# A change to a kernel

A Trainium2 kernel in Tile for eight cores. Each change is traced through the code before it is run; then its result is given, and at the end why.

## The inputs

From the reference program:

~~~python
kernel_name = 'mk_prb_d1_jaxref_r4_fc8c6e'
_drawn_inputs = setup_float32
def setup_float32(seed: int=0):
    np.random.seed(seed)
    _w = jnp.asarray
    def _L0_attn_setup():
        import jax, jax.numpy as jnp
        import numpy as np
        H = 16
        D_IN = 512
        D_H = D_IN // H
        key = jax.random.key(0)
        k1, k2, k3 = jax.random.split(key, 3)
        b, L = (2, 512)
        x = jax.random.normal(k1, (b, L, D_IN), dtype=jnp.float32)
        W_qkv = jax.random.normal(k2, (3 * D_IN, D_IN), dtype=jnp.float32) * D_IN ** (-0.5)
        W_o = jax.random.normal(k3, (D_IN, D_IN), dtype=jnp.float32) * D_IN ** (-0.5)
        return {'x': x, 'W_qkv': W_qkv, 'W_o': W_o}
    _L0_attn_in = _L0_attn_setup()
    def _L0_ffn_setup():
        import jax, jax.numpy as jnp
        import numpy as np
        EPS = 1e-06
        Q_B = 128.0
        def layer_norm(x):
            mean = jnp.mean(x, axis=-1, keepdims=True)
            var = jnp.var(x, axis=-1, keepdims=True)
            return (x - mean) / jnp.sqrt(var + EPS)
        def absmax_quant(x):
            gamma = jnp.max(jnp.abs(x), axis=-1, keepdims=True)
            x_hat = jnp.clip(x * Q_B / gamma, -Q_B + EPS, Q_B - EPS)
            return x_hat * gamma / Q_B
        def ternarize_weights(w):
            gamma = jnp.mean(jnp.abs(w))
            return jnp.sign(jnp.round(w / (gamma + EPS))) * gamma
        def bitlinear(x, w):
            xn = layer_norm(x)
            x_hat = xn + jax.lax.stop_gradient(absmax_quant(xn) - xn)
            w_hat = w + jax.lax.stop_gradient(ternarize_weights(w) - w)
            return jnp.einsum('bsd,od->bso', x_hat, w_hat)
        key = jax.random.key(0)
        k1, k2, k3 = jax.random.split(key, 3)
        B, S, D = (4, 512, 512)
        x = jax.random.normal(k1, (B, S, D), dtype=jnp.float32)
        w_fc = jax.random.normal(k2, (4 * D, D), dtype=jnp.float32) / np.sqrt(D)
        w_proj = jax.random.normal(k3, (D, 4 * D), dtype=jnp.float32) / np.sqrt(4 * D)
        return {'x': x, 'w_fc': w_fc, 'w_proj': w_proj}
    _L0_ffn_in = _L0_ffn_setup()
    _d = {'L0_attn_x': _L0_attn_in['x'], 'L0_attn_W_qkv': _L0_attn_in['W_qkv'], 'L0_attn_W_o': _L0_attn_in['W_o'], 'L0_ffn_w_fc': _L0_ffn_in['w_fc'], 'L0_ffn_w_proj': _L0_ffn_in['w_proj']}
    _x0 = _d['L0_attn_x']
    _d['L0_attn_x'] = jax.random.normal(jax.random.fold_in(jax.random.key(0), 1), (8, 1024, 512), dtype=_x0.dtype)
    del _x0
    return _d
def setup_float32(seed=0):
    import zlib
    import numpy as np
    out = dict(_drawn_inputs(seed))
    spreads = {}
    factors = {}
    for name, (base, spread) in spreads.items():
        noise = np.random.default_rng([zlib.crc32(name.encode()), seed]).standard_normal(out[name].shape)
        drawn = base * np.exp(spread * noise) if base else spread * noise
        out[name] = jnp.asarray(drawn.astype(out[name].dtype))
    for name, factor in factors.items():
        out[name] = (out[name] * factor).astype(out[name].dtype)
    return out
def setup_inputs():
    return {k: jnp.asarray(v).astype(jnp.bfloat16) for k, v in setup_float32(0).items()}
~~~

## The kernel

This version passes the check below.

~~~python
from contextlib import ExitStack
from concourse import bass, mybir
from concourse.libnrt import get_dma_mask_from_physical
from concourse.masks import make_identity
from concourse.replica_groups import CoreAddress, logical_to_physical_core_id
F32, BF16 = mybir.dt.float32, mybir.dt.bfloat16
AF, ALU, AX = mybir.ActivationFunctionType, mybir.AluOpType, mybir.AxisListType
ET = mybir.EngineType
ALL8 = [list(range(8))]
CORES = ("core_a", "core_b", "hbm")
def input_shard_spec():
    return {
        "L0_attn_x": (CORES, None, None),
        "L0_ffn_w_fc": (CORES, None),
        "L0_ffn_w_proj": (None, CORES),
    }
def route(arm, src, dst):
    base = arm.logical - arm.logical % 8
    s = logical_to_physical_core_id(base + src, arm.node_id_4)
    d = logical_to_physical_core_id(base + dst, arm.node_id_4)
    a = CoreAddress.from_physical(d)
    return a.pnc, a.rid, get_dma_mask_from_physical(s, d)
def kernel(tc, ins, outs):
    nc = tc.nc
    x, wqkv, wo = ins["L0_attn_x"], ins["L0_attn_W_qkv"], ins["L0_attn_W_o"]
    wfc, wproj, out = ins["L0_ffn_w_fc"], ins["L0_ffn_w_proj"], outs[0]
    S32 = 32 ** -0.5
    with (
        ExitStack() as stack,
        tc.sbuf_pool(name="per", bufs=1) as per,
        tc.sbuf_pool(name="ov", bufs=1) as ov,
        tc.sbuf_pool(name="wk", bufs=2) as wk,
        tc.psum_pool(name="ps", bufs=1) as ps,
        tc.psum_pool(name="pm", bufs=1) as pm,
        tc.tile_pool(name="dr", bufs=1, space=bass.MemoryType.DRAM) as dr,
        tc.manual_schedule(engines={ET.PE, ET.Activation, ET.DVE, ET.Pool, ET.SP}),
    ):
        x_sb = per.tile([128, 2, 4, 512], BF16, name="x_sb")
        xnT = per.tile([128, 4, 1024], BF16, name="xnT")
        s2b = per.tile([128, 1024], F32, name="s2b")
        woT = per.tile([128, 4, 512], BF16, name="woT")
        wfcA = per.tile([128, 8, 1024], BF16, name="wfcA")
        wpA = per.tile([128, 8, 1024], BF16, name="wpA")
        KT = per.tile([128, 12 * 342], BF16, name="KT")
        V33 = per.tile([128, 32, 4, 33], BF16, name="V33")
        O = per.tile([128, 8, 512], BF16, name="O")
        ident = per.tile([128, 128], BF16, name="ident")
        ones_b = per.tile([128, 128], BF16, name="ones_b")
        ones_f = per.tile([128, 128], F32, name="ones_f")
        mv = per.tile([128, 8, 2], F32, name="mv")
        r1 = per.tile([128, 8], F32, name="r1")
        nmr1 = per.tile([128, 8], F32, name="nmr1")
        s2 = per.tile([128, 8], F32, name="s2")
        s2p = per.tile([128, 2, 8], BF16, name="s2p")
        tmp8 = per.tile([128, 8], F32, name="tmp8")
        part = per.tile([128, 2], F32, name="part")
        partA = per.tile([128, 8, 2], F32, name="partA")
        psm = per.tile([128, 2], F32, name="psm")
        ngam = per.tile([128, 2], F32, name="ngam")
        thr = per.tile([128, 2], F32, name="thr")
        nthr = per.tile([128, 2], F32, name="nthr")
        eps5 = per.tile([128, 1], F32, name="eps5")
        m2 = per.tile([128, 4, 2], F32, name="m2")
        bq = per.tile([128, 4], F32, name="bq")
        negC = per.tile([128, 4], F32, name="negC")
        blk = per.tile([128, 4], BF16, name="blk")
        eps6 = per.tile([128, 1], F32, name="eps6")
        flag_i = per.tile([128, 1], mybir.dt.int32, name="flag_i")
        Rb = per.tile([128, 512], F32, name="Rb")
        off = [0]
        def early(shape, name, at=None):
            n = 2
            for s in shape[1:]:
                n *= s
            if at is not None:
                return ov.tile(shape, BF16, name=name, offset=at)
            t = ov.tile(shape, BF16, name=name, offset=off[0])
            off[0] += (n + 31) // 32 * 32
            return t
        wraw = early([128, 12, 512], "wraw")
        wT = early([128, 4, 1536], "wT")
        woraw = early([128, 4, 512], "woraw")
        wfraw = early([128, 2, 512], "wfraw")
        wpraw = early([128, 4, 256], "wpraw")
        QN = early([128, 12 * 342], "QN")
        Vc = early([128, 32, 128], "Vc")
        sqs = early([128, 2, 1024], "sq")
        vsb2 = [early([114, 1536], f"vsb{i}") for i in range(2)]
        wfT = early([128, 4, 256], "wfT", 0)
        wpT = early([128, 2, 512], "wpT", 2048)
        wfq = early([128, 1024], "wfq", 59424)
        wpq = early([128, 1024], "wpq", 61472)
        dg = early([128, 2, 8, 128], "dg", 8192)
        xr = x[0].rearrange("(jh p a) d -> jh p a d", jh=2, a=4)
        wr = wqkv.rearrange("(et p) d -> p et d", p=128)
        nc.sync.dma_start(out=x_sb[:, 0, 0:2], in_=xr[0, :, 0:2])
        nc.scalar.dma_start(out=x_sb[:, 0, 2:4], in_=xr[0, :, 2:4])
        nc.sync.dma_start(out=wraw[:, 0:4], in_=wr[:, 0:4])
        nc.scalar.dma_start(out=wraw[:, 4:8], in_=wr[:, 4:8])
        nc.sync.dma_start(out=wraw[:, 8:12], in_=wr[:, 8:12])
        nc.sync.dma_start(out=x_sb[:, 1], in_=xr[1])
        nc.sync.dma_start(out=wfraw[:], in_=wfc.rearrange("(k p) d -> p k d", p=128))
        nc.sync.dma_start(out=wpraw[:], in_=wproj.rearrange("(k p) f -> p k f", p=128))
        nc.sync.dma_start(out=woraw[:], in_=wo.rearrange("(k p) d -> p k d", p=128))
        nc.scalar.preload_act_table_set("natural_log_exp_and_others")
        make_identity(nc, ident[:])
        nc.vector.memset(ones_b[:], 1.0)
        nc.vector.memset(ones_f[:], 1.0)
        nc.vector.memset(eps5[:], 1e-5)
        nc.vector.memset(blk[:], 0.0)
        for b in range(4):
            nc.vector.memset(blk[32 * b : 32 * b + 32, b : b + 1], 1.0)
        nc.vector.memset(eps6[:], 1e-6)
        nc.vector.memset(V33[:, :, :, 32:33], 1.0)
        early_ps = [True]
        mi_n, s_n, s_bufs = [0], [0], [3]
        def big(shape=(128, 2, 512), dt=F32, name="s"):
            s_n[0] += 1
            return ps.tile(list(shape), dt, name=name, offset=4096 * (s_n[0] % s_bufs[0]))
        def mi(shape, dt, name):
            if early_ps[0]:
                mi_n[0] += 1
                k = mi_n[0] % 8
                if k < 6:
                    return ps.tile(shape, dt, name=name, offset=2048 * k)
                return pm.tile(shape, dt, name=name, tag=("ma", "mb")[k - 6], bufs=1)
            mi_n[0] += 1
            return pm.tile(shape, dt, name=name, tag=("ma", "mb")[mi_n[0] % 2], bufs=1)
        def mm(o, l, r, st, sp):
            nc.tensor.matmul(o, lhsT=l, rhs=r, start=st, stop=sp)
        def copy(eng, o, i):
            if eng is nc.scalar:
                nc.scalar.activation(o, i, AF.Copy)
            else:
                eng.tensor_copy(o, i)
        xn_tiles = {}
        def ln_stats(jh, a0):
            c = slice(4 * jh + a0, 4 * jh + a0 + 2)
            sts = [wk.tile([128, 6], F32, name="bst") for _ in range(2)]
            for i in range(2):
                nc.vector.bn_stats(sts[i][:], x_sb[:, jh, a0 + i])
            for i in range(2):
                nc.vector.bn_aggr(mv[:, 4 * jh + a0 + i], sts[i][:])
        def ln_rs(jh, a0):
            c = slice(4 * jh + a0, 4 * jh + a0 + 2)
            nc.scalar.activation(tmp8[:, c], mv[:, c, 1], AF.Ln, bias=eps5[:])
            nc.scalar.activation(r1[:, c], tmp8[:, c], AF.Exp, scale=-0.5)
        def ln_nmr(jh, a0):
            c = slice(4 * jh + a0, 4 * jh + a0 + 2)
            nc.vector.scalar_tensor_tensor(nmr1[:, c], mv[:, c, 0], -1.0, r1[:, c], ALU.mult, ALU.mult)
        def ln_apply(jh, a, eng):
            t = 4 * jh + a
            xn = wk.tile([128, 512], BF16, name="xn", bufs=4)
            if eng is nc.scalar:
                nc.scalar.activation(xn[:], x_sb[:, jh, a], AF.Identity, scale=r1[:, t : t + 1], bias=nmr1[:, t : t + 1])
            else:
                eng.tensor_scalar(xn[:], x_sb[:, jh, a], r1[:, t : t + 1], nmr1[:, t : t + 1], ALU.mult, ALU.add)
            xn_tiles[jh, a] = xn
        def ln2():
            nc.vector.tensor_tensor(s2[:], r1[:], r1[:], ALU.mult)
            nc.vector.tensor_tensor(s2[:], s2[:], mv[:, :, 1], ALU.mult)
            nc.scalar.activation(s2[:], s2[:], AF.Ln, bias=eps6[:])
            nc.scalar.activation(s2[:], s2[:], AF.Exp, scale=-0.5)
        def ln2b():
            nc.vector.tensor_copy(s2p[:, 0], s2[:])
            nc.vector.tensor_tensor(s2p[:, 1], s2[:], s2p[:, 0], ALU.subtract)
        def diag(k):
            i, c = k // 2, slice(4 * (k % 2), 4 * (k % 2) + 4)
            nc.vector.tensor_tensor(dg[:, i, c], ident[:].unsqueeze(1).to_broadcast([128, 4, 128]),
                                    s2p[:, i, c].unsqueeze(2).to_broadcast([128, 4, 128]), ALU.mult)
        def s2bc(jh):
            p = mi([128, 4, 128], F32, "pmb")
            for i in range(2):
                mm(p[:], ones_b[:], dg[:, i, 4 * jh : 4 * jh + 4], i == 0, i == 1)
            nc.vector.tensor_copy(s2b[:].rearrange("q (jh p a) -> q jh a p", jh=2, a=4)[:, jh], p[:])
        def xT(jh, a0, dst, engs, pool=None):
            p = mi([128, 2, 4, 128], BF16, "pmt")
            for i in range(2):
                for dc in range(4):
                    nc.tensor.transpose(p[:, i, dc], xn_tiles[jh, a0 + i][:, dc * 128 : dc * 128 + 128], ident[:])
            d = dst[:].rearrange("q dc (jh p a) -> q jh a dc p", jh=2, a=4)
            for i in range(2):
                copy(engs[i], d[:, jh, a0 + i], p[:, i])
        def wtrans(et0, eng):
            p = mi([128, 2, 4, 128], BF16, "pmw")
            for i in range(2):
                for dc in range(4):
                    nc.tensor.transpose(p[:, i, dc], wraw[:, et0 + i, dc * 128 : dc * 128 + 128], ident[:])
            copy(eng, wT[:].rearrange("q dc (et e) -> q et dc e", e=128)[:, et0 : et0 + 2], p[:])
        bounds = [0, 86, 171, 257, 342]
        qk_eng = [0]
        def qkproj(ch, et0, engs):
            t0, t1 = bounds[ch], bounds[ch + 1]
            n = t1 - t0
            p = mi([128, 2, 2, 86], F32, "pmq")
            for qk in range(2):
                for e in range(2):
                    for dc in range(4):
                        b = 341 * qk
                        mm(p[:, qk, e, :n], wT[:, dc, (et0 + e) * 128 : (et0 + e) * 128 + 128],
                           xnT[:, dc, b + t0 : b + t1], dc == 0, dc == 3)
            for qk, dst in ((0, QN), (1, KT)):
                d = dst[:].rearrange("q (t e) -> q e t", e=12)[:, et0 : et0 + 2, t0:t1]
                copy(engs[qk], d, p[:, qk, :, :n])
        def norms(ch):
            sq = sqs
            nm = wk.tile([128, 2], F32, name="nm", bufs=1)
            dq = wk.tile([128, 2, 128], BF16, name="dq", bufs=1)
            def n1():
                q, k = QN[:, 1024 * ch : 1024 * ch + 1024], KT[:, 4 + 1024 * ch : 1028 + 1024 * ch]
                nc.vector.tensor_tensor(sq[:, 0], q, q, ALU.mult)
                nc.vector.tensor_tensor(sq[:, 1], k, k, ALU.mult)
            def n2():
                p = mi([128, 2, 8, 4], F32, "pmn")
                for i in range(2):
                    for t in range(8):
                        mm(p[:, i, t], sq[:, i, 128 * t : 128 * t + 128], blk[:], True, True)
                nc.vector.tensor_reduce(nm[:], p[:].rearrange("p i t b -> p i (t b)"), AX.X, ALU.max)
                for i in range(2):
                    nc.vector.tensor_scalar(dq[:, i], ident[:], nm[:, i : i + 1], None, ALU.mult)
            def n3():
                p = mi([128, 2, 128], F32, "pmd")
                mm(p[:], ones_b[:], dq[:], True, True)
                nc.vector.tensor_reduce(m2[:, ch], p[:], AX.X, ALU.max)
                e = bq[:, ch : ch + 1]
                nc.vector.tensor_scalar(e, m2[:, ch, 0:1], m2[:, ch, 1:2], 1e-30, ALU.mult, ALU.add)
                nc.scalar.activation(e, e, AF.Ln)
                nc.scalar.activation(e, e, AF.Exp, scale=0.5)
            def n4():
                e = bq[:, ch : ch + 1]
                nc.vector.tensor_scalar(e, e, -1.02 * S32, 70.0, ALU.mult, ALU.add)
                nc.vector.tensor_scalar(negC[:, ch : ch + 1], e, 0.0, None, ALU.min)
                ready.add(ch)
                ksum(ch)
            return n1, n2, n3, n4
        def ksum(ch):
            k = KT[:, 4 + 1024 * ch : 1028 + 1024 * ch].rearrange("q (h j) -> q h j", h=4)
            t = wk.tile([128, 512], F32, name="u", bufs=4)[:].rearrange("q (h j) -> q h j", h=4)
            nc.gpsimd.tensor_tensor(t, k[:, :, 0:128], k[:, :, 128:256], ALU.add)
            n = 64
            while n:
                o = t[:, :, 0:n] if n > 1 else ks[:, 4 * ch : 4 * ch + 4].unsqueeze(2)
                nc.gpsimd.tensor_tensor(o, t[:, :, 0:n], t[:, :, n : 2 * n], ALU.add)
                n //= 2
        def safety():
            def s1():
                nc.vector.tensor_reduce(r32, ident[:].rearrange("p (g m) -> p m g", g=4), AX.X, ALU.add)
            def s2_():
                p = mi([32, 16], F32, "pmk")
                mm(p[:], r32, ks, True, True)
                nc.vector.tensor_copy(kq, p[:])
                nc.vector.tensor_tensor(kq, kq, kq, ALU.mult)
            def s3():
                p = mi([128, 4, 4], F32, "pml")
                mm(p[:], ones_f[0:32], kq, True, True)
                nc.vector.tensor_reduce(kk[:], p[:], AX.X, ALU.max)
                nc.vector.tensor_tensor(kk[:], kk[:], m2[:, :, 0], ALU.mult)
                nc.vector.tensor_scalar(kk[:], kk[:], 1e-30, None, ALU.add)
                nc.scalar.activation(kk[:], kk[:], AF.Ln)
                nc.scalar.activation(kk[:], kk[:], AF.Exp, scale=0.5)
            def s4():
                nc.vector.scalar_tensor_tensor(kk[:], kk[:], 1.03 * S32 / 1024, negC[:], ALU.mult, ALU.subtract)
                nc.vector.tensor_reduce(flag, kk[:], AX.X, ALU.max)
                nc.vector.tensor_scalar(flag, flag, 70.0, None, ALU.is_gt)
            def s5():
                with tc.collective(replica_groups=ALL8, shared_outs=[flags], sems=1) as cc:
                    (rv,) = cc.sems
                    inc = cc.remote_dma_broadcast_einops(flags, flag, remote_sem=rv, repeat="R p f -> S p R f")
                    cc.wait_inc(rv, inc, acquire=[flags])
            def s6():
                nc.vector.tensor_reduce(flag_i[:], flags.rearrange("p r f -> p f r"), AX.X, ALU.max)
            def s7():
                nonlocal unsafe
                unsafe = nc.values_load(flag_i[0:1, 0:1], min_val=0, max_val=1)
            return s1, s2_, s3, s4, s5, s6, s7
        unsafe = None
        r32, kq, ks = Rb[:, 0:32], Rb[0:32, 32:48], Rb[:, 64:80]
        kk, flag, flags = bq, psm[:, 0:1], partA[:].rearrange("p r f -> p (r f)")[:, 0:8].unsqueeze(2)
        ready = set()
        qd = {}
        QR = {}
        def qstore(ch):
            t = dr.tile([128, 1024], BF16, name=f"qd{ch}")
            nc.sync.dma_start(out=t[:], in_=QN[:, 1024 * ch : 1024 * ch + 1024])
            qd[ch] = t
        def qload(ch, qc):
            t = per.tile([128, 2, 1024], BF16, name="QR", bufs=4)
            src = qd[ch][:].rearrange("(a d) j -> d a j", a=4)
            for rg in range(4):
                nc.sync.dma_start(out=t[32 * rg : 32 * rg + 32], in_=src[:, 2 * qc : 2 * qc + 2])
            QR[ch, qc] = t
        vd = dr.tile([342, 1536], BF16, name="vd")
        vsbs = {}
        def vproj(vt, ec, eng=None):
            if ec == 0:
                vsbs[vt] = vsb2[vt % 2]
            p = mi([114, 512], F32, "pmv")
            tk = 682 + 114 * vt
            for dc in range(4):
                mm(p[:], xnT[:, dc, tk : tk + 114], wT[:, dc, ec * 512 : ec * 512 + 512], dc == 0, dc == 3)
            copy(eng or nc.vector, vsbs[vt][:, ec * 512 : ec * 512 + 512], p[:])
            if ec == 2:
                nc.sync.dma_start(out=vd[114 * vt : 114 * vt + 114], in_=vsbs[vt][:])
                h0, h1 = ((0, 10), (10, 20), (20, 32))[vt]
                vf = vd[:].flatten()[1024 : 1024 + 16384 * 32].rearrange("(hh p e) -> p hh e", p=128, e=128)
                nc.sync.dma_start(out=Vc[:, h0:h1], in_=vf[:, h0:h1])
                nc.gpsimd.tensor_copy(V33[:, h0:h1, :, 0:32], Vc[:, h0:h1].rearrange("q h (b d) -> q h b d", b=4))
        Pt = {}
        def step(segs):
            P = per.tile([128, 4, 512], BF16, name="P", bufs=6)
            w = 512 // len(segs)
            h0 = segs[0][1]
            for pair in range(2):
                s = big()
                for n, (c, h, half) in enumerate(segs):
                    q = QR[h // 4, min(c, 1)]
                    jq = 256 * (h % 4) + (128 if c == 3 else 0)
                    j = 4 + 256 * h + 128 * half
                    for i in range(2):
                        b = 2 * pair + i
                        sl = slice(32 * b, 32 * b + 32)
                        rhs = q[sl, :, jq : jq + 256] if c == 0 else q[sl, (0, 0, 1, 1)[c], jq : jq + w]
                        mm(s[:, i, n * w : n * w + w], KT[sl, j : j + 128], rhs, True, True)
                nc.scalar.activation(P[:, 2 * pair : 2 * pair + 2], s[:], AF.Exp, scale=S32, bias=negC[:, h0 // 4 : h0 // 4 + 1])
            for n, (c, h, half) in enumerate(segs):
                Pt[c, h, half] = (P, n * w, w)
        tiles_of = {0: (0, 1, 2, 3), 1: (4, 5), 2: (6,), 3: (7,)}
        def pv(c, hs):
            ts = tiles_of[c]
            p = mi([128, 4, 33], F32, "pmo")
            n = 0
            for h in hs:
                for i in range(len(ts)):
                    for half in range(2):
                        P, o, w = Pt[c, h, half]
                        for b in range(4):
                            mm(p[:, n], P[:, b, o + 128 * i : o + 128 * i + 128], V33[:, 2 * h + half, b],
                               half == 0 and b == 0, half == 1 and b == 3)
                    n += 1
            rl = wk.tile([128, 4, 1], F32, name="rl")
            nc.vector.reciprocal(rl[:, :n], p[:, :n, 32:33])
            if len(hs) == 1:
                o, q, l = O[:, ts[0] : ts[0] + n, 32 * hs[0] : 32 * hs[0] + 32], p[:, :n, 0:32], rl[:, :n]
            else:
                o = O[:, ts[0], 32 * hs[0] : 32 * hs[0] + 32 * n].rearrange("q (h d) -> q h d", h=n)
                q, l = p[:, :n, 0:32], rl[:, :n]
            nc.vector.tensor_tensor(o, q, l.to_broadcast([128, n, 32]), ALU.mult)
        hT = None
        def ffn1(ft, t2):
            r, k = ft // 2, ft % 2
            p = mi([128, 512], F32, "pmf")
            for dc in range(4):
                mm(p[:], wfcA[:, r, dc * 256 + 128 * k : dc * 256 + 128 * k + 128], xnT[:, dc, 512 * t2 : 512 * t2 + 512], dc == 0, dc == 3)
            nc.vector.tensor_tensor(hT[:, t2, ft], p[:], s2b[:, 512 * t2 : 512 * t2 + 512], ALU.mult)
        AA, VV = (nc.scalar, nc.scalar), (nc.vector, nc.vector)
        S_, V_ = nc.scalar, nc.vector
        p = mi([128, 128], F32, "warm")
        for _ in range(44):
            mm(p[:], ones_b[:], ones_b[:], True, True)
        ln_stats(0, 0)
        ln_rs(0, 0)
        ln_stats(0, 2)
        ln_rs(0, 2)
        ln_nmr(0, 0)
        ln_apply(0, 0, V_)
        ln_apply(0, 1, V_)
        ln_nmr(0, 2)
        ln_apply(0, 2, V_)
        ln_apply(0, 3, S_)
        wtrans(0, S_)
        xT(0, 0, xnT, AA)
        wtrans(2, S_)
        xT(0, 2, xnT, VV)
        wtrans(4, V_)
        wtrans(6, S_)
        ln_stats(1, 0)
        ln_stats(1, 2)
        qkproj(0, 0, AA)
        qkproj(0, 2, AA)
        wtrans(8, S_)
        qkproj(0, 4, AA)
        wtrans(10, S_)
        ln_rs(1, 0)
        ln_rs(1, 2)
        ln_nmr(1, 0)
        ln_nmr(1, 2)
        for a in range(4):
            ln_apply(1, a, (nc.gpsimd, V_)[a % 2])
        qkproj(0, 6, VV)
        qkproj(0, 8, AA)
        qkproj(0, 10, VV)
        qstore(0)
        qload(0, 0)
        n1, n2, n3, n4 = norms(0)
        n1()
        qkproj(1, 0, AA)
        qkproj(1, 2, AA)
        n2()
        qkproj(1, 4, AA)
        n3()
        xT(1, 0, xnT, AA)
        n4()
        xT(1, 2, xnT, AA)
        qkproj(1, 6, VV)
        qkproj(1, 8, VV)
        for i, raw in enumerate((wfraw, wpraw)):
            pos = wk.tile([128, 1024], BF16, name="pos", bufs=1)
            nc.scalar.activation(pos[:], raw[:].rearrange("q a b -> q (a b)"), AF.Abs, accum_out=part[:, i : i + 1])
        def g_exchange():
            with tc.collective(replica_groups=ALL8, shared_outs=[partA[:]], sems=1) as cc:
                (rv,) = cc.sems
                inc = cc.remote_dma_broadcast_einops(partA[:], part[:], remote_sem=rv, repeat="R p f -> S p R f")
                cc.wait_inc(rv, inc, acquire=[partA[:]])
        g_exchange()
        def fc_trans():
            p = mi([128, 4, 2, 128], BF16, "pmx")
            for k in range(2):
                for dc in range(4):
                    nc.tensor.transpose(p[:, dc, k], wfraw[:, k, dc * 128 : dc * 128 + 128], ident[:])
            nc.vector.tensor_copy(wfT[:].rearrange("q dc (k f) -> q dc k f", k=2), p[:])
            p = mi([128, 2, 4, 128], BF16, "pmy")
            for k in range(2):
                for oc in range(4):
                    nc.tensor.transpose(p[:, k, oc], wpraw[:, oc, k * 128 : k * 128 + 128], ident[:])
            nc.vector.tensor_copy(wpT[:].rearrange("q k (oc o) -> q k oc o", oc=4), p[:])
        def gamma():
            nc.vector.tensor_reduce(psm[:], partA[:].rearrange("p r f -> p f r"), AX.X, ALU.add)
        def gamma2():
            p = mi([128, 2], F32, "pmg")
            mm(p[:], ones_f[:], psm[:], True, True)
            nc.vector.tensor_scalar(ngam[:], p[:], -(2.0 ** -20), None, ALU.mult)
            nc.vector.tensor_scalar(thr[:], ngam[:], -0.5, 0.5e-6, ALU.mult, ALU.add)
            nc.vector.tensor_scalar(nthr[:], thr[:], -1.0, None, ALU.mult)
        def ternary(i):
            raw, q, dst = ((wfT, wfq, wfcA), (wpT, wpq, wpA))[i]
            flat = raw[:].rearrange("q a b -> q (a b)")
            pos = wk.tile([128, 1024], BF16, name="pos", bufs=1)
            if i == 0:
                nc.vector.tensor_scalar(pos[:], flat, thr[:, i : i + 1], None, ALU.is_gt)
                nc.vector.scalar_tensor_tensor(q[:], flat, nthr[:, i : i + 1], pos[:], ALU.is_lt, ALU.subtract)
            else:
                nc.gpsimd.tensor_scalar(pos[:], flat, thr[:, i : i + 1], None, ALU.is_gt)
                nc.gpsimd.tensor_scalar(q[:], flat, nthr[:, i : i + 1], None, ALU.is_lt)
                nc.gpsimd.tensor_tensor(q[:], q[:], pos[:], ALU.subtract)
            with tc.collective(replica_groups=ALL8, shared_outs=[dst[:]], sems=1) as cc:
                (rv,) = cc.sems
                inc = cc.remote_dma_broadcast_einops(dst[:], q[:], remote_sem=rv, repeat="R p f -> S p R f")
                cc.wait_inc(rv, inc, acquire=[dst[:]])
        def wo_trans(k0):
            if True:
                p = mi([128, 2, 4, 128], BF16, "pmz")
                for i in range(2):
                    for dc in range(4):
                        nc.tensor.transpose(p[:, i, dc], woraw[:, k0 + i, dc * 128 : dc * 128 + 128], ident[:])
                nc.vector.tensor_copy(woT[:].rearrange("q dc (k e) -> q k dc e", k=4)[:, k0 : k0 + 2], p[:])
        early_ps[0] = False
        fills = []
        F = lambda c, f: fills.append((c, f))
        def norm_items(ch):
            n1, n2, n3, n4 = norms(ch)
            return [(0, n1), (400, n2), (100, n3), (0, lambda: None), (0, n4)]
        def mix(*cols):
            n = max(map(len, cols))
            for i in range(n):
                for c in cols:
                    if i < len(c):
                        F(*c[i])
        QI = lambda ch: [(750, lambda i=i: qkproj(ch, 2 * i, VV)) for i in range(6)]
        VI = lambda vt: [(1050, lambda ec=ec: vproj(vt, ec)) for ec in range(3)]
        SL = lambda ch: [(0, lambda: (qstore(ch), qload(ch, 0)))]
        for ec in range(3):
            F(0, lambda ec=ec: vproj(0, ec, V_))
        F(*QI(1)[5])
        F(1100, fc_trans)
        F(0, lambda: (qstore(1), qload(1, 0)))
        mix(QI(2), norm_items(1) + [(0, gamma)])
        F(100, gamma2)
        F(0, lambda: (qstore(2), qload(2, 0)))
        mix(VI(1), [(0, lambda: ternary(0)), (0, lambda: None), (0, lambda: ternary(1))])
        mix(QI(3), norm_items(2), [(0, ln2), (0, lambda: None), (0, ln2b)] + [(0, lambda k=k: diag(k)) for k in range(3)])
        F(0, lambda: diag(3))
        F(0, lambda: (qstore(3), qload(3, 0)))
        F(600, lambda: s2bc(0))
        F(600, lambda: s2bc(1))
        mix(VI(2), norm_items(3), [(450, lambda: wo_trans(0)), (450, lambda: wo_trans(2))])
        def start_late():
            nonlocal hT
            hT = ov.tile([128, 2, 16, 512], BF16, name="hT", offset=0)
        F(0, start_late)
        F(0, lambda: late_tiles())
        F(0, lambda: rsum1())
        for t2 in range(2):
            for ft in range(16):
                F(1050, lambda ft=ft, t2=t2: ffn1(ft, t2))
        done = [0.0]
        def run_fill(target):
            while fills and done[0] < target:
                c, f = fills.pop(0)
                done[0] += c
                f()
        stepsA = [[(0, h, half)] for h in range(16) for half in range(2)]
        stepsB = [[(1, h, 0), (1, h, 1)] for h in range(16)]
        for c in (2, 3):
            stepsB += [[(c, h + i, half) for i in range(2) for half in range(2)] for h in range(0, 16, 2)]
        pend = []
        def after(segs):
            hs = [h for c, h, half in segs if half == 1]
            if hs:
                pend.append((segs[0][0], hs))
        gel, timed, now = [False, 0], [], [0]
        def gelu():
            gel[:] = True, now[0]
            for jh in range(2):
                for g in range(4):
                    v = hT[:, jh, 4 * g : 4 * g + 4]
                    nc.scalar.activation(v, v, AF.Gelu, scale=ngam[:, 0:1])
            nc.scalar.preload_act_table_set("natural_log_exp_and_others")
        st_sb = per.tile([128, 8, 2], F32, name="st_sb")
        sc = per.tile([128, 8], F32, name="sc")
        nmu = per.tile([128, 8], F32, name="nmu")
        def late_tiles():
            nonlocal t2b, h2s, hs2
            t2b = ov.tile([128, 8, 512], BF16, name="t2b", offset=32768)
            hs2 = ov.tile([128, 8, 512], BF16, name="hs2", offset=40960)
            h2s = ov.tile([128, 16, 512], BF16, name="h2", offset=51200)
        t2b = h2s = hs2 = None
        def h_tok(ft, jh, a):
            return hT[:, jh, ft, a:512:4]
        def scratch(jh):
            if jh == 0:
                return h2s[:], hs2[:]
            return wfcA[:].rearrange("q r (k o) -> q (r k) o", k=2), xnT[:].rearrange("q d (k o) -> q (d k) o", k=2)
        def sum_items(jh, eng):
            sm, v, A = scratch(jh)[1], hT[:, jh], eng.tensor_tensor
            return [
                lambda: A(sm[:, 0:4], v[:, 0:4], v[:, 4:8], ALU.add),
                lambda: A(sm[:, 4:8], v[:, 8:12], v[:, 12:16], ALU.add),
                lambda: A(sm[:, 0:4], sm[:, 0:4], sm[:, 4:8], ALU.add),
            ]
        def sq_items(jh, eng):
            sq, A = scratch(jh)[0], nc.vector.tensor_tensor
            its = []
            for k in range(0, 16, 2):
                v = hT[:, jh, k : k + 2]
                its.append(lambda k=k, v=v: eng.tensor_tensor(sq[:, k : k + 2], v, v, ALU.mult))
            for n in (8, 4):
                for g in range(0, n, 2):
                    its.append(lambda g=g, n=n: A(sq[:, g : g + 2], sq[:, g : g + 2], sq[:, n + g : n + g + 2], ALU.add))
            return its
        def stats(jh):
            p = mi([128, 4, 2], F32, "pms")
            for a in range(4):
                sq, sm = scratch(jh)
                for i, t in enumerate((sm, sq)):
                    for g in range(4):
                        mm(p[:, a, i : i + 1], t[:, g, a:512:4], ones_b[:, 0:1], g == 0, g == 3)
            nc.vector.tensor_scalar(st_sb[:, 4 * jh : 4 * jh + 4], p[:], 1.0 / 2048, None, ALU.mult)
        def stats_fin2(jh):
            c = slice(4 * jh, 4 * jh + 4)
            mu, ms = st_sb[:, c, 0], st_sb[:, c, 1]
            t = tmp8[:, c]
            nc.vector.tensor_scalar(nmu[:, c], mu, -1.0, None, ALU.mult)
            nc.vector.tensor_tensor(t, mu, mu, ALU.mult)
            nc.vector.tensor_tensor(t, ms, t, ALU.subtract)
            nc.vector.tensor_scalar(t, t, 0.0, None, ALU.max)
            nc.scalar.activation(t, t, AF.Ln, bias=eps6[:])
            nc.scalar.activation(sc[:, c], t, AF.Exp, scale=-0.5)
        def stats_fin3(jh):
            c = slice(4 * jh, 4 * jh + 4)
            nc.vector.tensor_scalar(sc[:, c], sc[:, c], ngam[:, 1:2], None, ALU.mult)
            st_ok.add(jh)
        def rsum1():
            v = wpA[:].rearrange("q r (k o) -> q (r k) o", k=2)
            w = hs2[:]
            nc.gpsimd.tensor_tensor(w, v[:, 0:8], v[:, 8:16], ALU.add)
            for n in (4, 2, 1):
                nc.gpsimd.tensor_tensor(w[:, 0:n], w[:, 0:n], w[:, n : 2 * n], ALU.add)
        def rsum2():
            p = mi([128, 512], F32, "pmr")
            mm(p[:], ones_b[:], hs2[:, 0], True, True)
            nc.vector.tensor_copy(Rb[:], p[:])
        yp = {}
        ysb = {}
        def open_acc():
            s_bufs[0] = 2
        def ffn2(t, part_, k):
            a, jh = t // 2, t % 2
            if part_ == 0:
                yp[t] = ps.tile([128, 512], F32, name="yp", offset=8192 + 2048 * k)[:]
            p = yp[t]
            for ft in range(4 * part_, 4 * part_ + 4):
                mm(p, h_tok(ft, jh, a), wpA[:, ft // 2, (ft % 2) * 512 : (ft % 2) * 512 + 512], ft == 0, ft == 15)
            if part_ == 3:
                c = 4 * jh + a
                u = s2b[:, 256 * t : 256 * t + 512] if t in (0, 2) else wk.tile([128, 512], F32, name="u", bufs=4)[:]
                yp[t] = u
                if jh in st_ok:
                    comb(t, p)
                else:
                    nc.vector.tensor_copy(u, p)
                    raw.append(t)
        st_ok, raw = set(), []
        def comb_raw(jh):
            for t in [t for t in raw if t % 2 == jh][:1]:
                raw.remove(t)
                comb(t)
        def comb(t, src=None):
            a, jh = t // 2, t % 2
            c, u = 4 * jh + a, yp[t]
            nc.vector.scalar_tensor_tensor(u, Rb[:], nmu[:, c : c + 1], u if src is None else src, ALU.mult, ALU.add)
            merge(t, lambda o, base: nc.vector.scalar_tensor_tensor(o, u, sc[:, c : c + 1], base, ALU.mult, ALU.add), ("f",))
            yp[t] = None
        parts = {t: set() for t in range(8)}
        def merge(t, add, got):
            a, jh = t // 2, t % 2
            base = t2b[:, t] if parts[t] else x_sb[:, jh, a]
            parts[t].update(got)
            add(t2b[:, t], base)
            if len(parts[t]) == 5:
                send(t)
        oTs = {}
        def otrans(t, d0, d1):
            p = mi([128, 4, 128], BF16, "pmot")
            for dc in range(d0, d1):
                nc.tensor.transpose(p[:, dc], O[:, t, dc * 128 : dc * 128 + 128], ident[:])
            oT = wk.tile([128, 4, 128], BF16, name="oT", bufs=3)
            nc.vector.tensor_copy(oT[:, d0:d1], p[:, d0:d1])
            oTs[t] = oT
        def last_op(t, pv_):
            oT = oTs[t]
            pv_()
            q = mi([128, 512], F32, "pmop")
            for dc in range(3):
                mm(q[:], oT[:, dc], woT[:, dc], dc == 0, False)
            otrans(t, 3, 4)
            mm(q[:], oTs[t][:, 3], woT[:, 3], False, True)
            merge(t, lambda o, base: nc.vector.tensor_tensor(o, q[:], base, ALU.add), range(4))
        def oproj(t, d0, d1):
            a, jh = t // 2, t % 2
            oT = oTs[t]
            q = mi([128, 512], F32, "pmop")
            for dc in range(d0, d1):
                mm(q[:], oT[:, dc], woT[:, dc], dc == d0, dc == d1 - 1)
            merge(t, lambda o, base: nc.vector.tensor_tensor(o, q[:], base, ALU.add), range(d0, d1))
        def send(t):
            a, jh = t // 2, t % 2
            rv, g = col.sems[t + 8 * redo], (gd2 if redo else gd)
            for arm in tc.SwitchCoreId([ET.Pool, ET.SP], n=128):
                me = arm.logical % 8
                if me:
                    pnc, rid, mask = route(arm, me, 0)
                    col.remote_dma(g[t, me], t2b[:, t], remote_sem=rv, pid=pnc, routing_id=rid, dma_engine_mask=mask)
                else:
                    col.wait_entry_barrier(synchronizes=[])
                    nc.sync.dma_start(out=o_t[a, jh, 0], in_=t2b[:, t])
                    n = sum(bin(route(arm, q, 0)[2]).count("1") for q in range(1, 8))
                    col.wait_inc(rv, n, acquire=[g[t, 1:8]])
                    nc.sync.dma_start(out=o_t[a, jh, 1:8], in_=g[t, 1:8])
        redo = False
        gd2 = nc.dram_tensor("gath2", [8, 8, 128, 512], BF16)
        gd = nc.dram_tensor("gath", [8, 8, 128, 512], BF16)
        o_t = out.rearrange("r (jh p a) d -> a jh r p d", jh=2, a=4)
        col = None
        def open_gather():
            nonlocal col
            col = stack.enter_context(tc.collective(replica_groups=ALL8, shared_outs=[gd[:], gd2[:]], sems=16))
        def OP(t, d0=0, d1=4):
            F(100 * (d1 - d0), lambda: otrans(t, d0, d1))
            F(262 * (d1 - d0), lambda: oproj(t, d0, d1))
        s1, s2_, s3, s4, s5, s6, s7 = safety()
        at = len(fills) - 17
        for i, f in enumerate((s1, s2_, s3, s4, s5, lambda: None, lambda: None, lambda: None, lambda: None, lambda: None, lambda: None, s6, lambda: None, s7)):
            fills.insert(at + 2 * i, (0, f))
        F(300, rsum2)
        F(0, gelu)
        F(0, open_acc)
        F(0, open_gather)
        F(0, lambda: [f() for f in sum_items(0, nc.gpsimd)])
        def first_pair():
            for pt in range(4):
                for a in range(2):
                    ffn2(2 * a, pt, a)
        for t in range(5):
            if t < 4:
                F(250, lambda t=t: otrans(t, 0, 4))
            if t > 0:
                F(1050, lambda t=t: oproj(t - 1, 0, 4))
        F(0, lambda: [f() for f in sq_items(0, nc.vector)[:8]])
        F(8400, first_pair)
        F(0, lambda: [f() for f in sq_items(0, nc.vector)[8:]])
        F(0, lambda: make_sides())
        order = [(2, 0), (3, 0), (0, 1), (1, 1), (2, 1), (3, 1)]
        ops = []
        for n, (a, jh) in enumerate(order):
            ops += [(1050, lambda t=2 * a + jh, pt=pt, n=n: ffn2(t, pt, n % 2)) for pt in range(4)]
        side = []
        def make_sides():
            st = lambda jh: [(0, lambda: (stats(jh), stats_fin2(jh))), (2000, lambda: None), (0, lambda: stats_fin3(jh))]
            cb = lambda jh: [(1300, lambda: comb_raw(jh))]
            side.extend(st(0) + cb(0) * 3)
            sides.extend(side)
            g = gel[1]
            sq, sm = sq_items(1, nc.gpsimd)[:4] + sq_items(1, nc.vector)[4:], sum_items(1, nc.gpsimd)
            for k in range(4):
                timed.append((g + 1 + k, sq[k]))
                timed.append((g + 2 + k // 2, sq[4 + k]))
            for k in range(2):
                timed.append((g + 5, sm[k]))
            for k in range(6):
                timed.append((g + 5 + k // 2, sq[8 + k]))
            A = nc.vector.tensor_tensor
            for k in (0, 2):
                s = scratch(1)[1]
                timed.append((g + 8, lambda k=k, s=s: A(s[:, k : k + 2], s[:, k : k + 2], s[:, 4 + k : 6 + k], ALU.add)))
            timed.append((g + 9, lambda: (sides.extend(st(1) + cb(1) * 4))))
        for it in ops:
            F(*it)
        sides = []
        def run_side(budget):
            while sides and budget > 0:
                c, f = sides.pop(0)
                budget -= c
                f()
        GEL = 13500
        tot = sum(c for c, _ in fills)
        rate = (tot + 1000 - GEL) / 64
        done[0] = 0.0
        steps = stepsA + stepsB
        def early(i, t):
            if i == {4: 49, 5: 50, 6: 57}[t]:
                fills.insert(0, (0, lambda: otrans(t, 0, 4)))
            if i == {4: 50, 5: 51, 6: 58}[t]:
                fills.insert(0, (0, lambda: oproj(t, 0, 4)))
        for i, segs in enumerate(steps):
            c, h = segs[0][:2]
            while (h // 4, min(c, 1)) not in QR or h // 4 not in ready:
                if c:
                    qload(h // 4, 1)
                else:
                    cc, f = fills.pop(0)
                    done[0] += cc
                    f()
            g0 = gel[0]
            step(segs)
            run_fill(rate * (i + 1) + GEL * g0)
            while pend and i >= 5:
                pv(*pend.pop(0))
            run_side(1500)
            now[0] = i + 1
            for it in [it for it in timed if it[0] <= i]:
                timed.remove(it)
                it[1]()
            after(segs)
            for t in (4, 5, 6):
                early(i, t)
        run_fill(1e18)
        while len(pend) > 1:
            pv(*pend.pop(0))
        otrans(7, 0, 3)
        assert not timed
        run_side(1e18)
        last_op(7, lambda: pv(*pend.pop(0)))
        assert not raw and all(len(p) == 5 for p in parts.values())
        def safe_rows(t):
            a, jh = t // 2, t % 2
            for h in range(16):
                ch = h // 4
                q = QS[ch]
                j, jq = 4 + 256 * h, 256 * (h % 4) + 128 * jh
                s = [big() for _ in range(2)]
                for b in range(4):
                    sl = slice(32 * b, 32 * b + 32)
                    mm(s[b // 2][:, b % 2, 0:256], q[sl, a % 2, jq : jq + 128], KT[sl, j : j + 256], True, True)
                rl = wk.tile([128, 4, 1], F32, name="rl")[:].rearrange("p a b -> p (a b)")
                mx, nb = rl[:, 0:2], rl[:, 2:3]
                for i in range(2):
                    nc.vector.tensor_reduce(mx[:, i : i + 1], s[i][:, :, 0:256], AX.XY, ALU.max)
                nc.vector.tensor_reduce(nb, mx, AX.X, ALU.max)
                nc.vector.tensor_scalar(nb, nb, -S32, None, ALU.mult)
                P = per.tile([128, 4, 512], BF16, name="P", bufs=6)
                for i in range(2):
                    nc.scalar.activation(P[:, 2 * i : 2 * i + 2, 0:256], s[i][:, :, 0:256], AF.Exp, scale=S32, bias=nb)
                p = mi([128, 4, 2, 128], BF16, "pmu")
                for b in range(4):
                    for half in range(2):
                        nc.tensor.transpose(p[:, b, half], P[:, b, 128 * half : 128 * half + 128], ident[:])
                PT = per.tile([128, 4, 512], BF16, name="P", bufs=6)
                pt = PT[:, :, 0:256].rearrange("q b (i k) -> q b i k", i=2)
                nc.vector.tensor_copy(pt, p[:])
                p = mi([128, 33], F32, "pmo")
                for b in range(4):
                    for half in range(2):
                        mm(p[:], pt[:, b, half], V33[:, 2 * h + half, b], b + half == 0, b + half == 4)
                nc.vector.reciprocal(rl[:, 3:4], p[:, 32:33])
                nc.vector.tensor_tensor(O[:, t, 32 * h : 32 * h + 32], p[:, 0:32], rl[:, 3:4].to_broadcast([128, 32]), ALU.mult)
        redo = True
        with tc.If(unsafe != 0):
            for qc in range(2):
                for ch in range(4):
                    qload(ch, qc)
                QS = [QR[ch, qc] for ch in range(4)]
                for t in range(4 * qc, 4 * qc + 4):
                    safe_rows(t)
                    parts[t] = set()
                    for k in range(4):
                        ffn2(t, k, t % 2)
                    otrans(t, 0, 4)
                    oproj(t, 0, 4)
        stack.close()
~~~

## The check

Each version is built for the chip and then run in the instruction-level simulator with its race detector on. The run must end, and the outputs must be finite and agree with the reference within bounds. A version can fail by a data race, a semaphore race, a deadlock, NaN or inf, wrong values, a read of memory that it has not written, or a refusal by the build. The simulator fills memory that was never written with NaN and refuses most reads of bytes that still belong to an earlier tile. Tile gives a tile its slot at its first write; tiles of one tag take their slots in the order in which the code first writes them, while other ready work may be reordered; a deadlock over slots is found when the kernel is built.

## Change 1, to the kernel above

~~~diff
--- before.py
+++ after.py
@@ -112,7 +112,7 @@
             nc.vector.memset(blk[32 * b : 32 * b + 32, b : b + 1], 1.0)
         nc.vector.memset(eps6[:], 1e-6)
         nc.vector.memset(V33[:, :, :, 32:33], 1.0)
-        early_ps = [True]
+        early_ps, one = [True], [False]
         mi_n, s_n, s_bufs = [0], [0], [3]
         def big(shape=(128, 2, 512), dt=F32, name="s"):
             s_n[0] += 1
@@ -125,7 +125,7 @@
                     return ps.tile(shape, dt, name=name, offset=2048 * k)
                 return pm.tile(shape, dt, name=name, tag=("ma", "mb")[k - 6], bufs=1)
             mi_n[0] += 1
-            return pm.tile(shape, dt, name=name, tag=("ma", "mb")[mi_n[0] % 2], bufs=1)
+            return pm.tile(shape, dt, name=name, tag="mb" if one[0] else ("ma", "mb")[mi_n[0] % 2], bufs=1)
         def mm(o, l, r, st, sp):
             nc.tensor.matmul(o, lhsT=l, rhs=r, start=st, stop=sp)
         def copy(eng, o, i):
@@ -582,11 +582,11 @@
         yp = {}
         ysb = {}
         def open_acc():
-            s_bufs[0] = 2
+            one[0] = True
         def ffn2(t, part_, k):
             a, jh = t // 2, t % 2
             if part_ == 0:
-                yp[t] = ps.tile([128, 512], F32, name="yp", offset=8192 + 2048 * k)[:]
+                yp[t] = pm.tile([128, 512], F32, name="yp", tag="ma", bufs=1)[:] if k == 0 else big()[:, 0]
             p = yp[t]
             for ft in range(4 * part_, 4 * part_ + 4):
                 mm(p, h_tok(ft, jh, a), wpA[:, ft // 2, (ft % 2) * 512 : (ft % 2) * 512 + 512], ft == 0, ft == 15)
@@ -692,7 +692,7 @@
         order = [(2, 0), (3, 0), (0, 1), (1, 1), (2, 1), (3, 1)]
         ops = []
         for n, (a, jh) in enumerate(order):
-            ops += [(1050, lambda t=2 * a + jh, pt=pt, n=n: ffn2(t, pt, n % 2)) for pt in range(4)]
+            ops += [(1050, lambda t=2 * a + jh, pt=pt, n=n: ffn2(t, pt, 0)) for pt in range(4)]
         side = []
         def make_sides():
             st = lambda jh: [(0, lambda: (stats(jh), stats_fin2(jh))), (2000, lambda: None), (0, lambda: stats_fin3(jh))]
@@ -803,7 +803,7 @@
                     safe_rows(t)
                     parts[t] = set()
                     for k in range(4):
-                        ffn2(t, k, t % 2)
+                        ffn2(t, k, 0)
                     otrans(t, 0, 4)
                     oproj(t, 0, 4)
         stack.close()
~~~

### Trace

1. The diff, hunk by hunk.
   - `early_ps, one = [True], [False]`: a new Python flag.
   - `mi`: after the early phase, `one[0]` sends every `mi` tile to tag "mb"; otherwise "ma" and "mb" alternate.
   - `open_acc` sets `one[0] = True` and leaves `s_bufs[0]` at 3, so `big` keeps cycling offsets 0, 4096, 8192.
   - `ffn2`: the accumulator is a `pm` tile of tag "ma" for k == 0, else `big()[:, 0]`, the first bank of a two-bank tile.
   - `ops`: k is 0 for all six later tiles. The redo branch also uses k 0.

2. PSUM space. `ps` spans offsets 0 to 12288 (three 4096-byte slots, six banks); `pm` has ma and mb, one bank each. That makes 8 banks, 16 KiB, as before. `big()[:, 0]` is [128, 512] F32, 2048 bytes, one bank. No growth.

3. Do "ma" users overlap? After `open_acc`, `mi` hands out only mb, so ma belongs to yp with k == 0. The last ma tile handed out before `open_acc`, a "pmo" of `pv`, has its last reader, a DVE multiply, already issued; the first ffn2 matmul waits for its release. Closed by program order of that read.

4. `first_pair` run by hand: for pt 0, a = 0 calls ffn2(0, 0, 0), yp[0] in ma; a = 1 calls ffn2(2, 0, 1), yp[2] = `big()[:, 0]`. Parts 1 to 3 alternate between them. Four matmuls a part, start at ft 0, stop at ft 15. The groups lie in different banks, so one start cannot clear the other's bits. At part 3, t = 0 copies to `s2b[:, 0:512]`, t = 2 to `s2b[:, 512:1024]`; both copies precede any later tile. The whole `first_pair` is a single fill, so no `step` runs inside it and no `big()` call comes between.

5. Does the `big` slot taken for yp[2] collide with the scores? The counter advances once, say to slot s; the two previous slots hold the last step's scores, whose Exp was issued in `step`. Slot s was last used three `big` calls earlier, with its Exp issued too. The next `big` that returns to s comes three calls later, after the DVE copy of yp[2]. Tile orders these by overlap of the offsets. Closed: each reader is issued before the reuse.

6. Later tiles: order (2,0),(3,0),(0,1),(1,1),(2,1),(3,1), t = 4,6,1,3,5,7, all in ma. Parts 0 to 3 of one tile are consecutive fills. Is a new yp first written before the old one's reader? ffn2(4, 3) issues `comb` or `tensor_copy` out of p before ffn2(6, 0) creates the next tile. With ma at bufs=1, the second matmul waits for that DVE read. Inserted fills (`early`, at index 0) and sides use only mb, so none lands in ma mid-accumulation.

7. Is any mb tile open across another `mi` call? This is the question that decides deadlock, mb now being one slot.
   - `otrans`: p written and copied inside. `oproj`: q written and merged inside. `stats`: p, then tensor_scalar. `pv`: p is read by reciprocal and multiply before return. All closed within the call.
   - `last_op(7, ...)`: `oT = oTs[t]`, then `pv_()` finishes its tile; then `q = mi(...)`, tag mb, three matmuls write it with stop False. Then `otrans(t, 3, 4)` calls `mi([128, 4, 128], BF16, "pmot")`, now mb as well, while q is still open: `mm(q[:], oTs[t][:, 3], woT[:, 3], False, True)` and merge come after.

8. Follow it. `one[0]` is True by then, since `open_acc` is a fill run before `run_fill(1e18)` ends. q's first write, the dc 0 matmul, takes the only mb slot. The transpose into "pmot" is its tile's first write and needs that slot, which is free only after q's last access, the DVE add in merge. That add follows the last matmul of q, which reads `oTs[7][:, 3]`, written by the copy out of pmot. So pmot waits for q's release, and q's release waits for pmot. `manual_schedule` with PE in program order also puts the pmot transpose before q's final matmul. A cycle.
   Before the change, consecutive `mi` calls alternated ma and mb, so q and pmot had separate slots and no cycle.

9. Correction check: could q and pmot differ in tag by some other branch? `tag="mb" if one[0] else ...` has none, and `early_ps[0]` was set False long before. Nothing resets `one`.

10. The remaining places. `safe_rows`: pmu is copied before pmo is created; each closes. Redo ffn2(t, k, 0): ma only, k 0 to 3 in sequence, then `otrans`, `oproj` in mb. No second cycle. `safe_rows` uses `big` with three slots; its s pair is read by reductions and Exp before the next h. Fine.

11. Weighing: the accumulator move and the extra score slot hold. The single-slot mb fails on every schedule in `last_op`, where q is held across `otrans`'s allocation. The slot cycle should be found while the kernel is built, before any value is computed. The forecast is a deadlock.

Verdict before the run: it deadlocks (chance of passing: 3 in 100).

### Result

The version deadlocked.

~~~text
concourse.bass_interp.DeadlockException: Deadlock detected!
Tile pmot_5123 (needed by I-5124, InstMatmult from kernel.py::625) is waiting for a slot of tag 'mb' of pool 'pm' (bufs=1); all of that tag's slots are held by pmop_5119.
If the tiles on a line above must be live at the same time, raise bufs= for their tag or give some of them another tag.
Core 0, ins I-5126, InstTensorCopy from kernel.py::627 deadlocked waiting for instruction I-5124, InstMatmult from kernel.py::625 to complete in instruction I-5126
Core 0, ins I-5127, InstMatmult from kernel.py::130 deadlocked waiting for instruction I-5126, InstTensorCopy from kernel.py::627 to complete in instruction I-5127
Core 0, ins I-5127, InstMatmult from kernel.py::130 deadlocked waiting for instruction I-5124, InstMatmult from kernel.py::625 to start in instruction I-5127
Core 0, ins I-5128, InstTensorTensor from kernel.py::637 deadlocked waiting for instruction I-5127, InstMatmult from kernel.py::130 to complete in instruction I-5128
Core 0, ins I-5128, InstTensorTensor from kernel.py::637 deadlocked waiting for instruction I-5126, InstTensorCopy from kernel.py::627 to start in instruction I-5128
Core 0, ins I-5129, BassTileSwitchBlock from kernel.py::648 deadlocked waiting for instruction I-5128, InstTensorTensor from kernel.py::637 to complete in instruction I-5129
Core 0, ins I-5306, BassTileConditionalBlock from kernel.py::797 deadlocked waiting for instruction I-5203, InstRemoteDMAHostgenTriggerAnt from kernel.py::652 to complete in instruction I-5306
Core 0, ins I-5306, BassTileConditionalBlock from kernel.py::797 deadlocked waiting for instruction I-5153, InstRemoteDMAHostgenTriggerAnt from kernel.py::652 to complete in instruction I-5306
Core 0, ins I-5306, BassTileConditionalBlock from kernel.py::797 deadlocked waiting for instruction I-5280, InstDMACopy from kernel.py::655 to complete in instruction I-5306
Core 0, ins I-5306, BassTileConditionalBlock fro
~~~

## Trying a fix

Steps 7 and 8 found it: pmop_5119 is `q` in `last_op`, holding the only "mb" slot; pmot_5123, needed by transpose I-5124, waits for it, while I-5127 and the add I-5128 wait behind. `q` needs another bank; "ma" has no accumulator left by then.

~~~diff
--- before.py
+++ after.py
@@ -630,5 +630,5 @@
             oT = oTs[t]
             pv_()
-            q = mi([128, 512], F32, "pmop")
+            q = pm.tile([128, 512], F32, name="pmop", tag="ma", bufs=1)
             for dc in range(3):
                 mm(q[:], oT[:, dc], woT[:, dc], dc == 0, False)
~~~

`run_fill(1e18)` has issued every `ffn2` before `last_op`, including the DVE read of the last accumulator, so `q` can take "ma" while "pmot" takes "mb". PSUM stays at eight banks, and the redo branch starts after the merge of `q`. Other "mb" tiles close within their calls. The remaining risk is a fault of the borrowed `big` bank or of the redo branch that the deadlock hid; the walk through both finds none. Chance of passing: 93 in 100.

The patched version passed the check.

The pass confirms that the cycle is gone and that the accumulators in "ma" and in the `big` slot hold in the check; the patched version was not run on a chip. The patch cures the fault by giving `q` its own bank and keeps the whole change. It gives up nothing that the change set out to do. Setting `one[0]` to False around `last_op` would be another place to mend.

## Why change 1 failed

The rule comes from the message and the code: a tag with one slot cannot hold two tiles that are live together, when closing the first depends on the second. Before the change, `mi` alternated "ma" and "mb" in its consecutive calls, and that kept `q` and "pmot" apart in `last_op`.

On a chip. The build stops while the instructions are being ordered, so no program exists and nothing reaches a chip.

The trace in hindsight. The forecast was right, and steps 7 and 8 decided it; the result settles the question put in step 7. That the accumulators in "ma" and in the `big` slot are sound, as steps 3 to 6 argue, is supported by the patched version, which keeps those lines; the failing version itself never reached them in a run. Step 10 named no second fault, and the patched version's run showed none.

To carry over. When a change sends all tiles of an allocator to one tag with `bufs=1`, look for each function that keeps such a tile open while calling a helper that allocates another, and check whether closing the first depends on the second, through data or through the order kept on an engine.
